# A change to a kernel

A Trainium2 kernel in raw Bass. Each change is traced through the code before it is run; then its result is given, and at the end why.

## The inputs

The reference program's inputs, by name, type and shape:

~~~text
x: float32 [12500, 256]
src: int32 [200000]
dst: int32 [200000]
L0_gnn_eps: float32 [1]
L0_gnn_W1: float32 [256, 512]
L0_gnn_b1: float32 [512]
L0_gnn_W2: float32 [512, 256]
L0_gnn_b2: float32 [256]
L0_gnn_gamma: float32 [256]
L0_gnn_beta: float32 [256]
L0_ffn_gate_w: float32 [256, 8]
L0_ffn_gate_b: float32 [8]
L0_ffn_w1: float32 [8, 256, 1024]
L0_ffn_b1: float32 [8, 1024]
L0_ffn_w2: float32 [8, 1024, 256]
L0_ffn_b2: float32 [8, 256]
~~~

## The kernel

This version passes the check below. Parts that the changes do not touch are left out, as marked.

~~~python
from contextlib import ExitStack
import numpy as np
import concourse.bass as bass
from concourse import mybir
ALU = mybir.AluOpType
ACT = mybir.ActivationFunctionType
AX = mybir.AxisListType
RMAX = bass.bass_isa.ReduceOp.max
F32 = mybir.dt.float32
F16 = mybir.dt.float16
I32 = mybir.dt.int32
U32 = mybir.dt.uint32
U8 = mybir.dt.uint8
P = 128
N = 12500
D = 256
NE = 200000
NX = 8
F = 1024
CAP = -(-5 * N // (4 * NX))
DK = D // P
# ... lines 22 to 24 left out
QT = 4
QN = QT * P
NQ = -(-N // QN)
NB = NQ * QT
ET = -(-NE // P)
EFULL = NE // P
ETAIL = NE - EFULL * P
GT = 8
RG = 4
NG = -(-ET // (GT * RG)) * RG
EP = NG * GT
PAD_DST = NB * P - QN + 255
SLOTS = QN * -(-CAP // QN)
# ... lines 38 to 44 stand in the diff
SKIP = float(1 << 24)
assert NQ % R5 == 0 and NG % RG == 0 and D == 2 * P and PAD_DST >= N
def walk(engine, stages, count, ring):
    def step(s):
        for stage, lag in stages:
            if 0 <= s - lag < count:
                stage(s - lag, (s - lag) % ring, (s - lag) // ring)
    for s in range(ring):
        step(s)
    with engine.Fori(1, count // ring - 1) as it:
        for j in range(ring):
            for stage, lag in stages:
                stage(it * ring + j - lag, (j - lag) % ring, it if j >= lag else it - 1)
    for s in range(count - ring, count + max(lag for _, lag in stages)):
        step(s)
def wait_count(engine, sem, value, register, step=1):
    if isinstance(value, int):
        engine.wait_ge(sem, value)
    else:
        engine.wait_ge(sem, register)
        engine.reg_add(register, register, step)
def counter(engine, name, start):
    register = engine.alloc_register(name)
    engine.reg_mov(register, start)
    return register
def at(q, n=1):
    return bass.ds(q * n, n)
def kernel_program(nc, x, src, dst, src_tail, dst_tail, eps, W1, b1, W2, b2, gamma, beta, gate_w, gate_b,
                   w1, xb1, w2, xb2, out):
    table = nc.dram_tensor("table", (NB * P, 2 * D), F16, kind="Internal").ap()
    buf = nc.dram_tensor("slot_rows", (NX * SLOTS, ROW), F32, kind="Internal").ap()
    with ExitStack() as whole:
        def keep(name, shape, dt):
            return whole.enter_context(nc.sbuf_tensor(name, shape, dt))
# ... lines 79 to 81 left out
        with ExitStack() as gnn:
            def hold(name, shape, dt):
                return gnn.enter_context(nc.sbuf_tensor(name, shape, dt))
            nodes = hold("nodes", [P, NQ, QT * D], F32)
            src_all = hold("src_all", [P, EP], I32)
            dst_all = hold("dst_all", [P, EP], F32)
            ctl = hold("ctl", [P, NG], I32)
            base = hold("base", [P, NB], F32)
            iota = hold("iota", [P, P], F16)
            stats = hold("stats", [P, DK, NQ * 6], F32)
# ... lines 92 to 97 left out
            stage_norm(nc, x, src, dst, src_tail, dst_tail, eps, W1, b1, W2, b2, gamma, beta, table,
                       ident, onesf, epsc, nodes, src_all, dst_all, ctl, base, iota, W1s, W2s, b1s, b2s, gam, bet)
            stage_edges(nc, table, buf, ident, nodes, src_all, dst_all, ctl, base, iota, stats, W1s, W2s, b1s, b2s)
            stage_route(nc, x, gate_w, gate_b, buf, out, ident, onesf, epsc, nodes, stats, gam, bet)
        stage_experts(nc, buf, w1, xb1, w2, xb2, out, ident)
def stage_norm(nc, x, src, dst, src_tail, dst_tail, eps, W1, b1, W2, b2, gamma, beta, table,
               ident, onesf, epsc, nodes, src_all, dst_all, ctl, base, iota, W1s, W2s, b1s, b2s, gam, bet):
    with ExitStack() as ctx:
        def sb(name, shape, dt):
            return ctx.enter_context(nc.sbuf_tensor(name, shape, dt))
        def sem(name):
            return ctx.enter_context(nc.semaphore(name))
        xin = sb("n_xin", [P, R5, QT, D], F32)
        pair = sb("n_pair", [P, R5, QT, 2 * D], F16)
        st = sb("n_st", [P, R5, QT, 6], F32)
        mv = sb("n_mv", [P, R5, QT, 2], F32)
        sd = sb("n_sd", [P, R5, QT], F32)
        off = sb("n_off", [P, R5, QT], F32)
        epsl = sb("n_epsl", [P, 1], F32)
        rsl = sb("n_rsl", [P, R5, QT], F32)
        selfs = sb("n_selfs", [P, 1], F32)
        epsb = sb("n_epsb", [P, 1], F32)
# ... lines 120 to 129 left out
        s_x = [sem(f"n_x{j}") for j in range(R5)]
        s_tab = [sem(f"n_tab{j}") for j in range(R5)]
        s_pad, s_src, s_dst, s_w, s_eps = sem("n_pad"), sem("n_src"), sem("n_dst"), sem("n_w"), sem("n_eps_in")
        s_self, s_epsc, s_const, s_id = sem("n_self"), sem("n_epsc"), sem("n_const"), sem("n_id")
        s_stat, s_var, s_std, s_rst, s_xn = sem("n_stat"), sem("n_var"), sem("n_std"), sem("n_rst"), sem("n_xn")
        s_hi, s_term, s_lo = sem("n_hi"), sem("n_term"), sem("n_lo")
        s_ext, s_all, s_rng = sem("n_ext_s"), sem("n_all"), sem("n_rng")
        with nc.Block() as block:
            @block.sync
            def _(sp):
                def load(q, j, rnd):
                    if not (isinstance(rnd, int) and rnd == 0):
                        sp.wait_ge(s_lo, q - R5 + 1)
                        sp.wait_ge(s_term, q - R5 + 1)
                    if isinstance(q, int) and q == NQ - 1:
                        sp.dma_start(xin[:, j, 0, :], x[q * QN:q * QN + P, :]).then_inc(s_x[j], 16)
                        sp.dma_start(xin[0:N - q * QN - P, j, 1, :], x[q * QN + P:N, :]).then_inc(s_x[j], 16)
                    else:
                        sp.dma_start(xin[:, j, :, :],
                                     x[at(q, QN), :].rearrange("(t p) d -> p t d", p=P)).then_inc(s_x[j], 16)
                def store(q, j, rnd):
                    sp.wait_ge(s_lo, q + 1)
                    sp.dma_start(table[at(q, QN), :].rearrange("(t p) d -> p t d", p=P),
                                 pair[:, j, :, :]).then_inc(s_tab[j], 16)
                sp.dma_start(epsb[:, :], eps.unsqueeze(0).broadcast_to((P, 1))).then_inc(s_eps, 16)
# ... lines 155 to 163 left out
                with sp.Fori(1, NQ // R5 - 1) as it:
                    for j in range(R5):
                        store(it * R5 + j - R5, j, it - 1)
                        load(it * R5 + j, j, it)
                for q in range(NQ - R5, NQ):
                    store(q - R5, q % R5, q // R5 - 1)
                    load(q, q % R5, q // R5)
                for q in range(NQ - R5, NQ):
                    store(q, q % R5, q // R5)
                for j in range(R5):
                    sp.wait_ge(s_tab[j], 16 * (NQ // R5))
                sp.wait_ge(s_src, 32)
            @block.gpsimd
# ... lines 177 to 183 stand in the diff
                nc.gpsimd.iota(base[:, :], pattern=[[P, NB]], base=0, channel_multiplier=0,
                               allow_small_or_imprecise_dtypes=True).then_inc(s_const, 1)
                nc.gpsimd.iota(iota[:, :], pattern=[[1, P]], base=0, channel_multiplier=0,
                               allow_small_or_imprecise_dtypes=True).then_inc(s_const, 1)
                pool.wait_ge(s_id, 1)
                nc.gpsimd.affine_select(out=ident[:, :], in_=ident[:, :], compare_op=ALU.not_equal, fill=1.0,
                                        base=0, pattern=[[-1, P]], channel_multiplier=1).then_inc(s_id, 1)
                def term(q, j, rnd):
                    wait_count(pool, s_xn, q + 1, normed)
                    nc.gpsimd.tensor_tensor(nodes[:, at(q), :].rearrange("p a b -> p (a b)"),
                                            xin[:, j, :, :].rearrange("p t d -> p (t d)"),
                                            selfs[:, 0:1].broadcast_to((P, QT * D)), ALU.mult).then_inc(s_term, 1)
                def extremes(q, j, rnd):
# ... lines 197 to 199 left out
                                                       ext[:, :, :].rearrange("p a g -> p (a g)"), P,
                                                       RMAX).then_inc(s_all, 1)
                normed = counter(pool, "n_normed", R5 + 1)
                pool.wait_ge(s_self, 1)
                walk(pool, [(term, 0), (extremes, 0)], NQ, R5)
                pool.wait_ge(s_id, 2)
                pool.wait_ge(s_const, 4)
            @block.scalar
            def _(act):
                act.dma_start(W1s[:, :, :], W1.rearrange("(k p) f -> p k f", p=P)).then_inc(s_w, 16)
                act.dma_start(W2s[:, :, :], W2.rearrange("(k p) f -> p k f", p=P)).then_inc(s_w, 16)
                with nc.allow_non_contiguous_dma(reason="small vectors"):
                    for tile, vector in ((b1s, b1), (b2s, b2), (gam, gamma), (bet, beta)):
# ... lines 213 to 219 stand in the diff
                    for t in range(QT):
                        ins = nc.scalar.activation(xin[:, j, t, :], xin[:, j, t, :], ACT.Identity,
                                                   bias=off[:, j, t:t + 1], scale=rsl[:, j, t:t + 1])
                    ins.then_inc(s_xn, 1)
# ... lines 224 to 238 stand in the diff
                    if isinstance(q, int) and q == NQ - 1:
                        dve.wait_ge(s_x[j], 16 * rnd + 32)
                    else:
                        dve.wait_ge(s_x[j], rnd * 16 + 16)
                    for t in range(QT):
                        ins = nc.vector.bn_stats(st[:, j, t, :], xin[:, j, t, :])
                    ins.then_inc(s_stat, 1)
                    wait_count(dve, s_stat, q + 1, stat_seen)
                    for t in range(QT):
                        ins = nc.vector.bn_aggr(mv[:, j, t, :], st[:, j, t, :])
                    ins.then_inc(s_var, 1)
                def norm(q, j, rnd):
                    dve.wait_ge(s_std, q + 1)
                    nc.vector.reciprocal(rsl[:, j, :], sd[:, j, :]).then_inc(s_rst, 1)
                    dve.wait_ge(s_rst, q * 2 + 1)
                    nc.vector.scalar_tensor_tensor(out=off[:, j, :], in0=mv[:, j, :, 0], scalar=-1.0,
# ... lines 255 to 263 stand in the diff
                    if q == 3:
                        dve.wait_ge(s_dst, 32)
                        nc.vector.tensor_copy(dst_all[:, :], dsti[:, :]).then_inc(s_rng, 1)
                        dve.wait_ge(s_rng, 1)
                        by_group = dst_all[:, :].rearrange("p (g t) -> p g t", t=GT)
                        nc.vector.tensor_reduce(low_of[:, :], by_group, AX.X, ALU.min).then_inc(s_ext, 1)
                        nc.vector.tensor_reduce(ext[:, 1, :], by_group, AX.X, ALU.max).then_inc(s_ext, 1)
                        dve.wait_ge(s_ext, 2)
                        nc.vector.tensor_scalar(ext[:, 0, :], low_of[:, :], -1.0, None, ALU.mult).then_inc(s_ext, 1)
                    if q == NQ - R5:
                        link = [1]
                        def then(ins):
# ... lines 276 to 279 left out
                        nc.vector.tensor_scalar(blki[:, 0, :], allx[:, 0, :], -1.0, None, ALU.mult).then_inc(s_rng, 1)
# ... lines 281 to 291 left out
                        then(nc.vector.tensor_scalar(packed[:, 0, :], blks[:, 1, :], 128.0, 128.0, ALU.mult, ALU.add))
                        then(nc.vector.scalar_tensor_tensor(out=packed[:, 1, :], in0=sfs[:, :], scalar=16384.0,
                                                            in1=packed[:, 0, :], op0=ALU.mult, op1=ALU.add))
                        nc.vector.tensor_tensor(ctl[:, :], packed[:, 1, :], blks[:, 0, :], ALU.add)
                walk(dve, [(stat, 0), (norm, 1), (low, 2), (ranges, 0)], NQ, R5)
def stage_edges(nc, table, buf, ident, nodes, src_all, dst_all, ctl, base, iota, stats, W1s, W2s, b1s, b2s):
    with ExitStack() as ctx:
        def sb(name, shape, dt):
            return ctx.enter_context(nc.sbuf_tensor(name, shape, dt))
        def psum(name, shape, dt):
            return ctx.enter_context(nc.psum_tensor(name, shape, dt))
        def sem(name):
            return ctx.enter_context(nc.semaphore(name))
# ... lines 305 to 313 stand in the diff
        zero = sb("e_zero", [P, ZR * ROW], F32)
        sums = psum("e_sums", [P, 2, 2 * D], F32)
        turned = psum("e_turned", [P, DK, QN], F32)
        up = psum("e_up", [P, 2, QN], F32)
        down = psum("e_down", [P, DK, QN], F32)
# ... lines 319 to 328 stand in the diff
            def _(sp):
                sp.wait_ge(s_zero, 1)
                with sp.Fori(0, NX * SLOTS // (P * ZR)) as c:
                    sp.wait_ge(s_got[0], c * (16 * GT) + 16 * GT)
                    sp.dma_start(buf[at(c, P * ZR), :].rearrange("(p r) d -> p (r d)", p=P),
                                 zero[:, :]).then_inc(s_zeroed, 16)
                sp.wait_ge(s_zeroed, 16 * (NX * SLOTS // (P * ZR)))
            @block.gpsimd
            def _(pool):
                free = pool.alloc_register("free")
                have = pool.alloc_register("have")
                pool.reg_mov(free, 1)
                pool.reg_mov(have, 1)
                nc.gpsimd.memset(zero[:, :], 0.0).then_inc(s_zero, 1)
                with pool.Fori(0, NG // RG) as it:
                    for r in range(RG):
                        pool.wait_ge(s_free, free)
                        pool.reg_add(free, free, 1)
                        nc.gpsimd.tensor_copy(idx[:, r, :], src_all[:, at(it * RG + r, GT)]).then_inc(s_idx, 1)
                        pool.wait_ge(s_idx, have)
                        pool.reg_add(have, have, 1)
                        for t in range(GT):
                            pool.indirect_dma_start(
                                got[:, r, t, :], None, table,
                                bass.IndirectOffsetOnAxis(ap=idx[:, r, t:t + 1], axis=0)).then_inc(s_got[r], 16)
            @block.tensor
            def _(pe):
                turn = pe.alloc_register("turn")
                done = pe.alloc_register("done")
# ... lines 358 to 370 stand in the diff
                            pe.wait_ge(s_mid, q * H1C + c - 1)
                        for k in range(DK):
                            ins = nc.tensor.matmul(up[:, c % 2, :], W1s[:, k, c * P:(c + 1) * P], hT[:, k, :],
                                                   start=(k == 0), stop=(k == DK - 1))
                        ins.then_inc(s_up, 1)
                    pe.wait_ge(s_mid, q * H1C + H1C)
                    for c in range(DK):
                        for k in range(H1C):
# ... lines 379 to 384 stand in the diff
                        first = pe.snap(word % 128)
                        end = pe.snap((word // 128) % 128)
                        whole = pe.snap(word // 16384)
                        pe.wait_ge(s_got[r], it * (16 * GT) + 16 * GT)
                        with pe.Fori(first, end):
                            half = pe.snap(turn) % 2
                            pe.wait_ge(s_hot, turn)
# ... lines 392 to 410 stand in the diff
                        nc.scalar.activation(mid[:, c, :], up[:, c % 2, :], ACT.Relu,
                                             bias=b1s[:, c:c + 1]).then_inc(s_mid, 1)
                    act.wait_ge(s_down, q + 1)
                    for c in range(DK):
                        nc.scalar.activation(
                            nodes[:, at(q), c * QN:(c + 1) * QN].rearrange("p a b -> p (a b)"), down[:, c, :],
                            ACT.Identity, bias=b2s[:, c:c + 1]).then_inc(s_h2, 1)
                with act.Fori(0, NQ) as q:
                    mlp(q)
            @block.vector
            def _(dve):
                turn = dve.alloc_register("turn")
                done = dve.alloc_register("done")
                last = dve.alloc_register("last")
                flushed = dve.alloc_register("flushed")
                dve.reg_mov(turn, 1)
# ... lines 427 to 442 stand in the diff
                with dve.Fori(0, NG // RG) as it:
                    for r in range(RG):
                        word = dve.value_load(ctl[0:1, at(it * RG + r)], min_val=0, max_val=1 << 20)
                        first = dve.snap(word % 128)
                        end = dve.snap((word // 128) % 128)
                        whole = dve.snap(word // 16384)
# ... lines 449 to 462 stand in the diff
                            half = dve.snap((dve.snap(turn) + 1) % 2)
# ... lines 464 to 491 stand in the diff
            return ctx.enter_context(nc.sbuf_tensor(name, shape, dt))
        def psum(name, shape, dt):
            return ctx.enter_context(nc.psum_tensor(name, shape, dt))
        def sem(name):
            return ctx.enter_context(nc.semaphore(name))
        bnv = sb("r_bnv", [P, DK, 2], F32)
        bns = sb("r_bns", [P, DK], F32)
        bnr = sb("r_bnr", [P, DK], F32)
        scale = sb("r_scale", [P, DK], F32)
        ms = sb("r_ms", [P, DK], F32)
        shift = sb("r_shift", [P, DK], F32)
        gw = sb("r_gw", [P, DK, NX], F32)
# ... lines 504 to 507 left out
        xin = sb("r_xin", [P, R5, QT, D], F32)
        row = sb("r_row", [P, R5, QT, ROW], F32)
        hbn = sb("r_hbn", [P, DK, QN], F32)
        xn = sb("r_xn", [P, QT, D], F32)
        xT = sb("r_xT", [P, DK, QN], F32)
        st = sb("r_st", [P, R5, QT, 6], F32)
        mv = sb("r_mv", [P, R5, QT, 2], F32)
        sd = sb("r_sd", [P, R5, QT], F32)
# ... lines 516 to 519 left out
        hot = sb("r_hot", [P, QT, NX], F32)
# ... lines 521 to 529 left out
        back = psum("r_back", [P, DK, QN], F32)
        logit = psum("r_logit", [P, QT, NX], F32)
        count = psum("r_count", [P, QT, NX], F32)
        s_gw, s_const, s_tri, s_rows, s_bn = sem("r_gw_s"), sem("r_const"), sem("r_tri_s"), sem("r_rows"), sem("r_bn")
        s_bnsd = sem("r_bnsd")
        s_x = [sem(f"r_x{j}") for j in range(R5)]
        s_out = [sem(f"r_out{j}") for j in range(R5)]
        s_scat = [sem(f"r_scat{j}") for j in range(R5)]
        s_hbn, s_turn, s_x2, s_var, s_std, s_rstd, s_xn, s_back, s_xT, s_logit = (
            sem("r_hbn_s"), sem("r_turn"), sem("r_x2_s"), sem("r_var"), sem("r_std"), sem("r_rstd"), sem("r_xn_s"),
            sem("r_back_s"), sem("r_xT_s"), sem("r_logit_s"))
        s_stat, s_hotv, s_hot, s_count, s_slotv, s_slot, s_node = (
            sem("r_stat"), sem("r_hotv"), sem("r_hot_s"), sem("r_count_s"), sem("r_slotv"), sem("r_slot_s"),
            sem("r_node_s"))
        with nc.Block() as block:
            @block.sync
            def _(sp):
                sp.dma_start(gw[:, :, :], gate_w.rearrange("(k p) e -> p k e", p=P)).then_inc(s_gw, 16)
                sp.dma_start(gb[:, :], gate_b.unsqueeze(0).broadcast_to((P, NX))).then_inc(s_gw, 16)
                def load(q, j, rnd):
                    if not (isinstance(rnd, int) and rnd == 0):
                        sp.wait_ge(s_x2, q - R5 + 1)
                    if isinstance(q, int) and q == NQ - 1:
                        sp.dma_start(xin[:, j, 0, :], x[q * QN:q * QN + P, :]).then_inc(s_x[j], 16)
                        sp.dma_start(xin[0:N - q * QN - P, j, 1, :], x[q * QN + P:N, :]).then_inc(s_x[j], 16)
                    else:
                        sp.dma_start(xin[:, j, :, :],
                                     x[at(q, QN), :].rearrange("(t p) d -> p t d", p=P)).then_inc(s_x[j], 16)
                def store(q, j, rnd):
                    sp.wait_ge(s_x2, q + 1)
                    if isinstance(q, int) and q == NQ - 1:
                        sp.dma_start(out[q * QN:q * QN + P, :], row[:, j, 0, 0:D]).then_inc(s_out[j], 16)
                        sp.dma_start(out[q * QN + P:N, :], row[0:N - q * QN - P, j, 1, 0:D]).then_inc(s_out[j], 16)
                    else:
                        sp.dma_start(out[at(q, QN), :].rearrange("(t p) d -> p t d", p=P),
                                     row[:, j, :, 0:D]).then_inc(s_out[j], 16)
                walk(sp, [(load, 0), (store, 3)], NQ, R5)
                for j in range(R5):
                    sp.wait_ge(s_out[j], 16 * (NQ // R5) + (16 if j == (NQ - 1) % R5 else 0))
            @block.gpsimd
            def _(pool):
                ready = counter(pool, "r_ready", R5 + 1)
                nc.gpsimd.memset(row[:, :, :, D + 3:D + 4], 0.0).then_inc(s_rows, 1)
                nc.gpsimd.memset(seen[:, :, :], 0.0).then_inc(s_const, 1)
                nc.gpsimd.iota(rev[:, :], pattern=[[-1, NX]], base=NX, channel_multiplier=0,
                               allow_small_or_imprecise_dtypes=True).then_inc(s_const, 1)
                nc.gpsimd.iota(node1[:, :], pattern=[[P, NB]], base=1, channel_multiplier=1,
                               allow_small_or_imprecise_dtypes=True).then_inc(s_const, 1)
                nc.gpsimd.affine_select(out=tri[:, :], in_=onesf[:, :], compare_op=ALU.is_ge, fill=0.0,
                                        base=0, pattern=[[1, P]], channel_multiplier=-1).then_inc(s_tri, 1)
                bound = pool.to_reg(NX * SLOTS - 1)
                def scatter(q, j, rnd):
                    wait_count(pool, s_slot, q + 1, ready)
                    for t in range(QT):
                        pool.indirect_dma_start(
                            buf, bass.IndirectOffsetOnAxis(ap=slots[:, j, t:t + 1], axis=0), row[:, j, t, :], None,
# ... lines 586 to 588 left out
                for j in range(R5):
                    pool.wait_ge(s_scat[j], 16 * QT * (NQ // R5))
            @block.tensor
            def _(pe):
                def turn(q, j, rnd):
# ... lines 594 to 600 left out
                    ins.then_inc(s_turn, 1)
# ... lines 602 to 610 left out
                def gate(q, j, rnd):
                    pe.wait_ge(s_xT, q + 1)
                    if not (isinstance(q, int) and q == 0):
                        pe.wait_ge(s_hot, q)
# ... lines 615 to 619 left out
                def counts(q, j, rnd):
                    pe.wait_ge(s_hot, q + 1)
# ... lines 622 to 630 left out
            def _(act):
                act.wait_ge(s_bn, 1)
                nc.scalar.activation(bns[:, :], bnv[:, :, 1], ACT.Sqrt, bias=epsc[:, 0:1]).then_inc(s_bnsd, 1)
                act.wait_ge(s_bn, 2)
                def norm(q, j, rnd):
                    if not (isinstance(q, int) and q == 0):
                        act.wait_ge(s_turn, q)
# ... lines 638 to 650 left out
                def std(q, j, rnd):
                    act.wait_ge(s_var, q + 1)
                    nc.scalar.activation(sd[:, j, :], mv[:, j, :, 1], ACT.Sqrt, bias=epsc[:, 0:1]).then_inc(s_std, 1)
                def columns(q, j, rnd):
# ... lines 655 to 657 left out
                    nc.scalar.activation(xT[:, :, :], back[:, :, :], ACT.Identity).then_inc(s_xT, 1)
                walk(act, [(columns, 3), (rows, 2), (norm, 0), (std, 1)], NQ, R5)
            @block.vector
            def _(dve):
# ... lines 662 to 667 left out
                nc.vector.tensor_tensor(scale[:, :], bnr[:, :], gam[:, :], ALU.mult).then_inc(s_node, 1)
                dve.wait_ge(s_node, 2)
                nc.vector.tensor_tensor(ms[:, :], bnv[:, :, 0], scale[:, :], ALU.mult).then_inc(s_node, 1)
                dve.wait_ge(s_node, 3)
                nc.vector.tensor_tensor(shift[:, :], bet[:, :], ms[:, :], ALU.subtract).then_inc(s_bn, 1)
# ... lines 673 to 676 left out
                def add(q, j, rnd):
                    dve.wait_ge(s_turn, q + 1)
# ... lines 679 to 685 left out
                    nc.vector.tensor_tensor(row[:, j, :, 0:D], turned[:, :, :], xin[:, j, :, :],
                                            ALU.add).then_inc(s_x2, 1)
# ... lines 688 to 690 left out
                    ins.then_inc(s_stat, 1)
                    wait_count(dve, s_stat, q + 1, stat_seen)
# ... lines 693 to 695 left out
                def norm(q, j, rnd):
                    dve.wait_ge(s_std, q + 1)
                    nc.vector.reciprocal(row[:, j, :, D], sd[:, j, :]).then_inc(s_rstd, 1)
# ... lines 699 to 702 left out
                def pick(q, j, rnd):
# ... lines 704 to 719 left out
                    nc.vector.tensor_tensor(hot[:, :, :], rev[:, :].unsqueeze(1).broadcast_to((P, QT, NX)),
                                            best[:, :].unsqueeze(2).broadcast_to((P, QT, NX)),
                                            ALU.is_equal).then_inc(s_hotv, 1)
# ... lines 723 to 725 left out
                    nc.vector.tensor_tensor(seen[:, QT, :], seen[:, QT - 1, :], hot[:, QT - 1, :],
                                            ALU.add).then_inc(s_hot, 1)
                def place(q, j, rnd):
# ... lines 729 to 733 left out
                    dve.wait_ge(s_hot, q + 1)
# ... lines 735 to 738 left out
                    nc.vector.tensor_scalar(over[:, :], pos[:, :], float(CAP), SKIP, ALU.is_gt,
                                            ALU.mult).then_inc(s_slotv, 1)
                    then(5, nc.vector.tensor_scalar(pad[:, :], node1[:, at(q, QT)], float(N), SKIP, ALU.is_gt,
                                                    ALU.mult))
                    nc.vector.tensor_scalar(row[:, j, :, D + 2], node1[:, at(q, QT)], 1.0, None,
                                            ALU.mult).then_inc(s_slotv, 1)
# ... lines 745 to 747 left out
                    nc.vector.tensor_tensor(slots[:, j, :], slot2[:, :], pad[:, :], ALU.add).then_inc(s_slot, 1)
                walk(dve, [(place, 4), (add, 1), (pick, 3), (norm, 1)], NQ, R5)
def stage_experts(nc, buf, w1, xb1, w2, xb2, out, ident):
    with ExitStack() as ctx:
        def sb(name, shape, dt):
            return ctx.enter_context(nc.sbuf_tensor(name, shape, dt))
        def psum(name, shape, dt):
            return ctx.enter_context(nc.psum_tensor(name, shape, dt))
        def sem(name):
            return ctx.enter_context(nc.semaphore(name))
        NS = NX * SG
        R8 = 2 * SG
        RR = 4
# ... lines 761 to 770 left out
        row = sb("x_row", [P, RR, QT, ROW], F32)
# ... lines 772 to 795 left out
        s_row = [sem(f"x_row{j}") for j in range(RR)]
        s_scat = [sem(f"x_scat{j}") for j in range(RR)]
        s_zero, s_first, s_groups, s_w, s_whi, s_split = (
            sem("x_zero"), sem("x_first"), sem("x_groups_s"), sem("x_w"), sem("x_whi"), sem("x_split"))
        s_xn, s_turn, s_xT, s_xlo, s_up, s_mid, s_mlo, s_down, s_exp, s_meta, s_yv, s_res = (
            sem("x_xn_s"), sem("x_turn"), sem("x_xT_s"), sem("x_xlo"), sem("x_up_s"), sem("x_mid_s"), sem("x_mlo"),
            sem("x_down_s"), sem("x_exp"), sem("x_meta"), sem("x_yv"), sem("x_res_s"))
# ... lines 803 to 821 left out
        with nc.Block() as block:
            @block.sync
            def _(sp):
# ... lines 825 to 833 left out
                def fetch(e, h):
                    sp.dma_start(w1f[:, :, :], w1[at(e), :, :].rearrange("a (k p) f -> p (a k) f", p=P)).then_inc(s_w, 16)
                    sp.dma_start(w2f[:, :, :], w2[at(e), :, :].rearrange("a (k p) d -> p (a k) d", p=P)).then_inc(s_w, 16)
                    with nc.allow_non_contiguous_dma(reason="small vector"):
                        sp.dma_start(b1f[:, :], xb1[at(e), :].rearrange("a (c p) -> p (a c)", p=P)).then_inc(s_w, 16)
                    sp.dma_start(b2s[:, h, :], xb2[at(e), :].broadcast_to((P, D))).then_inc(s_w, 16)
                def load(s, j, rnd):
                    if not (isinstance(s, int) and s < RR):
                        sp.wait_ge(s_res, s - RR + 1)
                    sp.dma_start(row[:, j % RR, :, :],
                                 buf[at(s, QN), :].rearrange("(t p) d -> p t d", p=P)).then_inc(s_row[j % RR], 16)
                with nc.allow_non_contiguous_dma(reason="one word of the first slot of each group"):
                    sp.dma_start(first_row[:, :, :], buf.rearrange("(e g n) d -> n e g d", g=SG, n=QN)[0:1, :, :, D + 2]
                                 ).then_inc(s_first, 16)
# ... lines 848 to 850 left out
            def _(pool):
# ... lines 852 to 855 left out
                def low_hidden(s, j, rnd):
                    def work():
                        if not (isinstance(s, int) and s < 2):
                            pool.wait_ge(s_down, s - 1)
                        for c in range(FC):
                            pool.wait_ge(s_mid, s * FC + c + 1)
                            nc.gpsimd.tensor_tensor(midl[:, j % 2, c, :], midf[:, c % MB, :], midh[:, j % 2, c, :],
                                                    ALU.subtract).then_inc(s_mlo, 1)
                    def skip():
                        if not (isinstance(s, int) and s == 0):
                            pool.wait_ge(s_mlo, s * FC)
                        pool.sem_inc(s_mlo, FC)
# ... lines 868 to 880 left out
            def _(pe):
# ... lines 882 to 884 left out
                def turn(s, j, rnd):
# ... lines 886 to 892 left out
                    ins.then_inc(s_turn, 1)
                def product_up(s, j, rnd):
                    h = j // SG
                    def work():
                        pe.wait_ge(s_split, expert(j, rnd) + 1)
                        pe.wait_ge(s_xlo, s + 1)
                        for c in range(FC):
                            cols = slice(c * P, (c + 1) * P)
                            if not (isinstance(s, int) and s == 0 and c < MB):
                                pe.wait_ge(s_mid, s * FC + c + 1 - MB)
# ... lines 903 to 906 left out
                            ins.then_inc(s_up, 1)
                    def skip():
                        if not (isinstance(s, int) and s == 0):
                            pe.wait_ge(s_up, s * FC)
                        pe.sem_inc(s_up, FC)
                    branch(ups, j, work, skip)
                def product_down(s, j, rnd):
                    h = j // SG
                    def work():
# ... lines 916 to 925 left out
                        ins.then_inc(s_down, 1)
                    def skip():
                        if not (isinstance(s, int) and s == 0):
                            pe.wait_ge(s_down, s)
                        pe.sem_inc(s_down, 1)
# ... lines 931 to 933 left out
            def _(act):
                take, branch = group_counts(act)
                mids = act.alloc_register("mids_word")
                def columns(s, j, rnd):
                    act.wait_ge(s_turn, s + 1)
                    if not (isinstance(s, int) and s < 2):
                        act.wait_ge(s_up, s * FC - FC)
                    nc.scalar.activation(xTh[:, j % 2, :, :], turned[:, :, :], ACT.Identity,
                                         scale=X_SCALE).then_inc(s_xT, 1)
                def expo(s, j, rnd):
# ... lines 944 to 946 left out
                    nc.scalar.activation(ex[:, :, :], row[:, j % RR, :, D + 4:ROW], ACT.Exp).then_inc(s_exp, 1)
                def hidden(s, j, rnd):
                    h = j // SG
                    def work():
                        if not (isinstance(s, int) and s < 2):
                            act.wait_ge(s_down, s - 1)
                        act.wait_ge(s_split, expert(j, rnd) + 1)
                        for c in range(FC):
                            act.wait_ge(s_up, s * FC + c + 1)
                            if not (isinstance(s, int) and s == 0 and c < MB):
                                act.wait_ge(s_mlo, s * FC + c + 1 - MB)
                            for m in (midf[:, c % MB, :], midh[:, j % 2, c, :]):
                                ins = nc.scalar.activation(m, up[:, c % MB, :], ACT.Relu, bias=b1s[:, h, c:c + 1],
                                                           scale=MID_SCALE / (X_SCALE * W_SCALE))
                            ins.then_inc(s_mid, 1)
                    def skip():
                        if not (isinstance(s, int) and s == 0):
                            act.wait_ge(s_mid, s * FC)
                        act.sem_inc(s_mid, FC)
                    branch(mids, j, work, skip)
                def split(s, j, rnd):
# ... lines 968 to 970 left out
                    if not (isinstance(s, int) and e == 1):
                        act.wait_ge(s_down, (e - 1) * SG)
# ... lines 973 to 981 left out
            def _(dve):
                dve.wait_ge(s_first, 16)
                nc.vector.tensor_scalar(taken[:, :, :], first_row[:, :, :], 0.5, None, ALU.is_gt).then_inc(s_groups, 1)
                dve.wait_ge(s_groups, 1)
                nc.vector.tensor_reduce(groups[:, :, :].rearrange("p a b -> p (a b)"), taken[:, :, :], AX.X,
                                        ALU.add).then_inc(s_groups, 1)
                dve.wait_ge(s_groups, 2)
                nc.vector.scalar_tensor_tensor(out=words[:, :], in0=groups[:, :, 1], scalar=8.0, in1=groups[:, :, 0],
                                               op0=ALU.mult, op1=ALU.add).then_inc(s_groups, 1)
                take, branch = group_counts(dve)
                ends = dve.alloc_register("ends_word")
                def norm(s, j, rnd):
                    dve.wait_ge(s_row[j % RR], landed(j, rnd) * 16)
                    if not (isinstance(s, int) and s == 0):
                        dve.wait_ge(s_turn, s)
# ... lines 997 to 1018 left out
                def meta(s, j, rnd):
# ... lines 1020 to 1022 left out
                    nc.vector.tensor_reduce(tot[:, :], ex[:, :, :], AX.X, ALU.add).then_inc(s_meta, 1)
# ... lines 1024 to 1079 left out
    ins, aps = {}, {}
# ... lines 1081 to 1087 left out
~~~

## The check

Each version is built for the chip and then run in the instruction-level simulator with its race detector on. The run must end, and the outputs must be finite and agree with the reference within bounds. A version can fail by a data race, a semaphore race, a deadlock, NaN or inf, wrong values, a read of memory that it has not written, or a refusal by the build. The simulator fills memory that was never written with NaN and refuses most reads of bytes that still belong to an earlier tile.

## Change 1, to the kernel above

~~~diff
--- before.py
+++ after.py
@@ -38,7 +38,6 @@
 SG = SLOTS // QN
 ROW = D + 12
 R5 = 5
-LOW = 2048.0
 X_SCALE, W_SCALE, MID_SCALE = 2.0 ** 10, 2.0 ** 8, 2.0 ** 4
 EPS = 1e-5
 BIG = 3.4028234663852886e38
@@ -177,7 +176,7 @@
             def _(pool):
                 nc.gpsimd.memset(src_all[:, EFULL:EP], 0).then_inc(s_pad, 1)
                 nc.gpsimd.memset(dsti[:, EFULL:EP], PAD_DST).then_inc(s_pad, 1)
-                nc.gpsimd.memset(epsl[:, :], EPS / LOW**2).then_inc(s_epsc, 1)
+                nc.gpsimd.memset(epsl[:, :], EPS / X_SCALE**2).then_inc(s_epsc, 1)
                 nc.gpsimd.memset(epsc[:, :], EPS).then_inc(s_const, 1)
                 nc.gpsimd.memset(ident[:, :], 0.0).then_inc(s_id, 1)
                 nc.gpsimd.memset(onesf[:, :], 1.0).then_inc(s_const, 1)
@@ -213,7 +212,7 @@
                         act.dma_start(tile[:, :], vector.rearrange("(c p) -> p c", p=P)).then_inc(s_w, 16)
                 def std(q, j, rnd):
                     act.wait_ge(s_var, q + 1)
-                    nc.scalar.activation(sd[:, j, :], mv[:, j, :, 1], ACT.Sqrt, scale=1.0 / LOW**2,
+                    nc.scalar.activation(sd[:, j, :], mv[:, j, :, 1], ACT.Sqrt, scale=1.0 / X_SCALE**2,
                                          bias=epsl[:, 0:1]).then_inc(s_std, 1)
                 def parts(q, j, rnd):
                     act.wait_ge(s_rst, q * 2 + 2)
@@ -224,15 +223,14 @@
                     if not (isinstance(rnd, int) and rnd == 0):
                         act.wait_ge(s_tab[j], rnd * 16)
                     act.wait_ge(s_xn, q + 1)
-                    nc.scalar.activation(pair[:, j, :, 0:D], xin[:, j, :, :], ACT.Identity,
-                                         scale=1.0 / LOW).then_inc(s_hi, 1)
+                    nc.scalar.activation(pair[:, j, :, 0:D], xin[:, j, :, :], ACT.Identity).then_inc(s_hi, 1)
                 act.wait_ge(s_epsc, 1)
                 walk(act, [(std, 0), (parts, 1)], NQ, R5)
                 act.wait_ge(s_w, 96)
             @block.vector
             def _(dve):
                 dve.wait_ge(s_eps, 16)
-                nc.vector.tensor_scalar(selfs[:, :], epsb[:, :], 1.0, 1.0 / LOW, ALU.add,
+                nc.vector.tensor_scalar(selfs[:, :], epsb[:, :], 1.0, 1.0 / X_SCALE, ALU.add,
                                         ALU.mult).then_inc(s_self, 1)
                 stat_seen = counter(dve, "n_stat_seen", R5 + 1)
                 def stat(q, j, rnd):
@@ -255,9 +253,8 @@
                                                    in1=rsl[:, j, :], op0=ALU.mult, op1=ALU.mult).then_inc(s_rst, 1)
                 def low(q, j, rnd):
                     dve.wait_ge(s_hi, q + 1)
-                    nc.vector.scalar_tensor_tensor(
-                        out=pair[:, j, :, D:2 * D], in0=pair[:, j, :, 0:D], scalar=-LOW, in1=xin[:, j, :, :],
-                        op0=ALU.mult, op1=ALU.add).then_inc(s_lo, 1)
+                    nc.vector.tensor_tensor(pair[:, j, :, D:2 * D], xin[:, j, :, :], pair[:, j, :, 0:D],
+                                            ALU.subtract).then_inc(s_lo, 1)
                 def ranges(q, j, rnd):
                     if not isinstance(q, int):
                         return
@@ -305,9 +302,7 @@
         ZR = 8
         got = sb("e_got", [P, RG, GT, 2 * D], F16)
         idx = sb("e_idx", [P, RG, GT], I32)
-        rel = sb("e_rel", [P, GT], F16)
         hot = sb("e_hot", [P, 2, GT, P], F16)
-        part = sb("e_part", [P, D], F32)
         hrow = sb("e_hrow", [P, QT, D], F32)
         hT = sb("e_hT", [P, DK, QN], F32)
         mid = sb("e_mid", [P, H1C, QN], F32)
@@ -319,10 +314,10 @@
         s_flush = sem("e_flush")
         s_free, s_idx, s_zero, s_zeroed = sem("e_free"), sem("e_idx_s"), sem("e_zero_s"), sem("e_zeroed")
         s_got = [sem(f"e_got{r}") for r in range(RG)]
-        s_rel, s_hot, s_sum, s_part, s_add = sem("e_rel_s"), sem("e_hot_s"), sem("e_sum"), sem("e_part_s"), sem("e_add")
-        s_hrow, s_turn, s_hT, s_up, s_mid, s_down, s_h2, s_stat = (
+        s_hot, s_sum, s_add = sem("e_hot_s"), sem("e_sum"), sem("e_add")
+        s_hrow, s_turn, s_hT, s_up, s_mid, s_down, s_h2 = (
             sem("e_hrow_s"), sem("e_turn"), sem("e_hT_s"), sem("e_up_s"), sem("e_mid_s"), sem("e_down_s"),
-            sem("e_h2"), sem("e_stat"))
+            sem("e_h2"))
         blocks_of = nodes[:, :, :].rearrange("p q (t d) -> p (q t) d", d=D)
         with nc.Block() as block:
             @block.sync
@@ -358,13 +353,15 @@
                 pe.reg_mov(turn, 1)
                 pe.reg_mov(done, 0)
                 pe.sem_inc(s_free, RG)
-                def mlp(q):
+                pe.sem_inc(s_turn, 1)
+                def transposes(q):
                     pe.wait_ge(s_hrow, q + 1)
                     for k in range(DK):
                         for t in range(QT):
                             ins = nc.tensor.transpose(turned[:, k, t * P:(t + 1) * P],
                                                       hrow[:, t, k * P:(k + 1) * P], ident[:, :])
                     ins.then_inc(s_turn, 1)
+                def products(q):
                     pe.wait_ge(s_hT, q + 1)
                     for c in range(H1C):
                         if c >= 2:
@@ -379,6 +376,9 @@
                             ins = nc.tensor.matmul(down[:, c, :], W2s[:, k, c * P:(c + 1) * P], mid[:, k, :],
                                                    start=(k == 0), stop=(k == H1C - 1))
                     ins.then_inc(s_down, 1)
+                def quad(number):
+                    return nc.s_assert_within(number, 0, NQ - 1,
+                                              skip_runtime_bounds_check_because="stage_norm packs it")
                 with pe.Fori(0, NG // RG) as it:
                     for r in range(RG):
                         word = pe.value_load(ctl[0:1, at(it * RG + r)], min_val=0, max_val=1 << 20)
@@ -392,19 +392,25 @@
                             pe.wait_ge(s_add, turn)
                             pe.reg_add(turn, turn, 1)
                             for t in range(GT):
-                                ins = nc.tensor.matmul(sums[:, half, :], hot[:, half, t, :], got[:, r, t, :],
-                                                       start=(t == 0), stop=(t == GT - 1))
+                                for part in range(2):
+                                    ins = nc.tensor.matmul(sums[:, half, 0:D], hot[:, half, t, :],
+                                                           got[:, r, t, part * D:(part + 1) * D],
+                                                           start=(t == 0 and part == 0),
+                                                           stop=(t == GT - 1 and part == 1))
                             ins.then_inc(s_sum, 1)
                         pe.wait_ge(s_sum, turn)
                         pe.sem_inc(s_free, 1)
                         with pe.If(pe.snap(done) < whole):
-                            with pe.Fori(done, whole) as quad_no:
-                                mlp(nc.s_assert_within(quad_no, 0, NQ - 1, skip_runtime_bounds_check_because="stage_norm packs it"))
+                            with pe.Fori(done, whole) as number:
+                                with pe.If(number > 0):
+                                    products(quad(pe.snap(number - 1)))
+                                transposes(quad(number))
                         pe.reg_mov(done, whole)
+                products(NQ - 1)
             @block.scalar
             def _(act):
                 def mlp(q):
-                    act.wait_ge(s_turn, q + 1)
+                    act.wait_ge(s_turn, q + 2)
                     nc.scalar.activation(hT[:, :, :], turned[:, :, :], ACT.Identity).then_inc(s_hT, 1)
                     for c in range(H1C):
                         act.wait_ge(s_up, q * H1C + c + 1)
@@ -427,16 +433,21 @@
                 dve.reg_mov(done, 0)
                 dve.reg_mov(last, 0)
                 dve.reg_mov(flushed, 1)
-                nc.vector.memset(sums[:, :, :], 0.0).then_inc(s_sum, 1)
+                nc.vector.memset(sums[:, :, 0:D], 0.0).then_inc(s_sum, 1)
                 dve.wait_ge(s_sum, 1)
                 dve.sem_inc(s_add, 1)
-                def add_sums(half, b, s_first, s_second, first_count):
+                def add_sums(half, b):
                     row = blocks_of[:, b, :].rearrange("p a d -> p (a d)")
-                    nc.vector.scalar_tensor_tensor(
-                        out=part[:, :], in0=sums[:, half, D:2 * D], scalar=1.0 / LOW, in1=row,
-                        op0=ALU.mult, op1=ALU.add).then_inc(s_first, 1)
-                    dve.wait_ge(s_first, first_count)
-                    return nc.vector.tensor_tensor(row, sums[:, half, 0:D], part[:, :], ALU.add).then_inc(s_second, 1)
+                    return nc.vector.scalar_tensor_tensor(out=row, in0=sums[:, half, 0:D], scalar=1.0 / X_SCALE,
+                                                          in1=row, op0=ALU.mult, op1=ALU.add)
+                def batch_stats(q, width=QN):
+                    dve.wait_ge(s_h2, q * DK + DK)
+                    for c in range(DK):
+                        nc.vector.bn_stats(stats[:, c, at(q, 6)], nodes[:, at(q), c * QN:c * QN + width].rearrange(
+                            "p a b -> p (a b)"))
+                def quad(number):
+                    return nc.s_assert_within(number, 0, NQ - 1,
+                                              skip_runtime_bounds_check_because="stage_norm packs it")
                 def block_no(register):
                     return at(nc.s_assert_within(dve.snap(register), 0, NB - 1,
                                                  skip_runtime_bounds_check_because="stage_norm packs it"))
@@ -449,14 +460,14 @@
                         with dve.Fori(first, end) as number:
                             half, other = dve.snap(dve.snap(turn) % 2), dve.snap((dve.snap(turn) + 1) % 2)
                             b, before = block_no(number), block_no(last)
-                            nc.vector.tensor_scalar(rel[:, :], dst_all[:, at(it * RG + r, GT)], base[:, b],
-                                                    None, ALU.subtract).then_inc(s_rel, 1)
-                            dve.wait_ge(s_rel, turn)
-                            nc.vector.tensor_tensor(
-                                hot[:, half, :, :], iota[:, :].unsqueeze(1).broadcast_to((P, GT, P)),
-                                rel[:, :].unsqueeze(2).broadcast_to((P, GT, P)), ALU.is_equal).then_inc(s_hot, 1)
+                            nc.vector.scalar_tensor_tensor(
+                                out=hot[:, half, :, :],
+                                in0=dst_all[:, at(it * RG + r, GT)].unsqueeze(2).broadcast_to((P, GT, P)),
+                                scalar=base[:, b], in1=iota[:, :].unsqueeze(1).broadcast_to((P, GT, P)),
+                                op0=ALU.subtract, op1=ALU.is_equal).then_inc(s_hot, 1)
                             dve.wait_ge(s_sum, turn)
-                            add_sums(other, before, s_part, s_add, turn)
+                            dve.wait_ge(s_add, turn)
+                            add_sums(other, before).then_inc(s_add, 1)
                             dve.reg_mov(last, number)
                             dve.reg_add(turn, turn, 1)
                         with dve.If(dve.snap(done) < whole):
@@ -464,28 +475,21 @@
                             before = block_no(last)
                             dve.wait_ge(s_sum, turn)
                             dve.wait_ge(s_add, turn)
-                            add_sums(half, before, s_flush, s_flush, flushed)
-                            dve.reg_add(flushed, flushed, 1)
+                            add_sums(half, before).then_inc(s_flush, 1)
                             dve.wait_ge(s_flush, flushed)
                             dve.reg_add(flushed, flushed, 1)
+                            nc.vector.memset(sums[:, :, 0:D], 0.0)
                             with dve.Fori(done, whole) as number:
-                                q = nc.s_assert_within(number, 0, NQ - 1,
-                                                       skip_runtime_bounds_check_because="stage_norm packs it")
+                                q = quad(number)
+                                dve.wait_ge(s_turn, q + 1)
                                 nc.vector.tensor_scalar(hrow[:, :, :].rearrange("p t d -> p (t d)"),
                                                         nodes[:, at(q), :].rearrange("p a b -> p (a b)"),
                                                         1.0, None, ALU.mult).then_inc(s_hrow, 1)
-                                dve.wait_ge(s_turn, q + 1)
-                            nc.vector.memset(sums[:, :, :], 0.0)
+                                with dve.If(number > 1):
+                                    batch_stats(quad(dve.snap(number - 2)))
                         dve.reg_mov(done, whole)
-                with dve.Fori(0, NQ - 1) as q:
-                    dve.wait_ge(s_h2, q * DK + DK)
-                    for c in range(DK):
-                        nc.vector.bn_stats(stats[:, c, at(q, 6)],
-                                           nodes[:, at(q), c * QN:(c + 1) * QN].rearrange("p a b -> p (a b)"))
-                dve.wait_ge(s_h2, NQ * DK)
-                for c in range(DK):
-                    nc.vector.bn_stats(stats[:, c, (NQ - 1) * 6:NQ * 6],
-                                       nodes[:, NQ - 1, c * QN:c * QN + N - (NQ - 1) * QN])
+                batch_stats(NQ - 2)
+                batch_stats(NQ - 1, N - (NQ - 1) * QN)
 def stage_route(nc, x, gate_w, gate_b, buf, out, ident, onesf, epsc, nodes, stats, gam, bet):
     with ExitStack() as ctx:
         def sb(name, shape, dt):
~~~

### Trace

1. The hunks, in order.
 - Constants: `LOW` goes and `X_SCALE` = 1024 replaces it.
 - `stage_norm` Pool and ACT: `epsl`, the Sqrt scale, and the scale on `pair[..., 0:D]`.
 - `stage_norm` DVE: `selfs`, and `low` becomes a subtract.
 - `stage_edges` buffers: `rel`, `part`, `s_rel`, `s_part` and `s_stat` go.
 - PE: `mlp` is split into `transposes` and `products`, with a pre-increment of `s_turn`. The high and low halves now accumulate in `sums[:, half, 0:D]`, and products run one quad late.
 - ACT: waits `s_turn` at q + 2.
 - DVE: `add_sums` is one instruction, `batch_stats` moves into the quad loop, `hot` is one instruction, the `sums` memset moves ahead of the hrow loop, and `s_flush` counts one per flush.

2. Scales. `sd` becomes std/1024, so `rsl` is 1024/std and `xin` holds 1024·n. A normalised value over 256 columns is at most about 16, so the high half is at most about 16400, inside fp16. The low half is `xin` minus the high half, at most a few units. `sums` holds 1024 times the edge sum and `add_sums` multiplies by 1/1024. `selfs` = (1+eps)/1024 matches. The stale rows of the last quad hold 1024·n from an earlier round and are normalised again to finite values. The arithmetic closes.

3. One-hot. `scalar_tensor_tensor` reads `dst_all` (fp32, broadcast), a `[P,1]` scalar `base[:, b]` and `iota` (fp16), and writes fp16. All are SBUF operands on VectorE and start at partition 0. The integers are exact in fp32. Legal and correct.

4. Accumulation. Per turn there are 16 matmuls of 256 columns into one bank. Only `t == 0 and part == 0` starts the group and only the last stops it. The Trainium skill's PSUM page says the first clears the bank's bits and the others add. Each half of `sums` is 2 KiB, one bank, so the two halves never share one. Columns D to 2D are neither written nor read now. Closed.

5. Turn counters. The initial memset makes `s_sum` 1 and `sem_inc` makes `s_add` 1. Turn 1: DVE writes `hot[:, 1]`, waits `s_sum` 1 and `s_add` 1, and adds `sums[:, 0]`, which is zero. PE waits `s_hot` 1 and `s_add` 1, writes half 1, and `s_sum` becomes 2. Turn 2: DVE writes `hot[:, 0]`, waits `s_sum` 2 and adds half 1. At turn 3 `hot[:, 1]` is rewritten, and `s_sum` ≥ 2 was seen at turn 2, so matmul 1 has finished with it. `s_add` ≥ n at turn n covers the earlier add to the same row.

6. MLP pipeline. `s_turn` starts at 1. DVE for q = 0 waits 1; PE transposes 0 and it becomes 2; ACT waits q + 2 = 2. For q = 1, DVE waits 2, so `hrow` is free. PE runs products(0), which waits `s_hT` 1, so ACT has read `turned` before transposes(1) overwrites it. ACT copies `hT` for q = 1 after its own `s_down` wait for q = 0. Products(24) runs after the loop. A middle trip, q = 12: `batch_stats(10)` waits `s_h2` 22, from products(10), which PE ran ahead of transposes(11), already observed through `s_turn` ≥ 13. No cycle. The last calls cover 23 and 24, with width 12500 − 24·512 = 212.

7. `s_flush`: one increment per flush, with `flushed` 1, 2, 3. The wait precedes the hrow reads and the memset, so the flush's own read of `sums` is over before the memset.

8. The moved memset. Old order: hrow loop, memset, then at the next turn `rel` with `s_rel` and `dve.wait_ge(s_rel, turn)`, then `hot`, then the add. That `s_rel` wait came from an instruction queued behind the memset. New order: `nc.vector.memset(sums[:, :, 0:D], 0.0)` with no increment, the hrow copy, perhaps `bn_stats`, then the next turn's `hot`, two waits and `add_sums(other, before)`, which reads `sums[:, other, 0:D]`. Does any wait after the memset depend on it?

9. Test with numbers. Suppose the flush comes with `turn` = n. It waits `s_sum` ≥ n and `s_add` ≥ n before the memset. The hrow loop for a single quad q waits `s_turn` ≥ q + 1, set by transposes(q − 1), from an earlier hrow, or for q = 0 by `pe.sem_inc(s_turn, 1)`. `batch_stats(q − 2)` waits for ACT results of an earlier quad. The next Fori trip still has `turn` = n, so `dve.wait_ge(s_sum, turn)` and `dve.wait_ge(s_add, turn)` ask for n again, both met before the memset issued. DVE never waits on `s_hot` or `s_hrow`. No semaphore on this path follows the memset.

10. Is the path reached? There are 16 edges per node, about 8192 per quad against 1024 per group, if destinations are spread and ordered. Then a flush happens about every eight groups and covers one quad. With two quads, the second's `s_turn` wait would cover the memset through the first hrow; with one it does not. The lines that form `ctl` are partly left out, but 25 quads over about 196 groups make single-quad flushes the common case.

11. Does queue order suffice on VectorE? The Trainium skill's VectorE page says the DRAIN does not make a same-engine read-after-write safe and that a semaphore is needed; on hardware one intervening DVE op also removed the stale read. Here hrow and `hot` intervene, so silicon may well return zeros. The check's race detector judges ordering, however, and the new code itself places `dve.wait_ge(s_add, turn)` between two adds that also have `hot` between them. Whether `value_load` or the loop branches count as an order is not shown.

12. PE's write after the memset: matmul n waits `s_hot` n, incremented by `hot` behind the memset on the same FIFO engine, so that pair is ordered by the later completion. The other half, read by DVE at turn n, is the exposed one.

13. Remaining places. `nodes` written by ACT for q follows products(q), which follows the hrow read. The `stats` writes end with the block. The new `pe.sem_inc(s_turn, 1)` precedes every transpose through the hrow wait, so no wait can be met by the wrong increment.

14. Weighing. Values, counters and deadlock close. The one open fault is the memset of `sums` followed by a DVE read with no wait between, because the removed `s_rel` wait carried that order. It recurs after nearly every single-quad flush. The forecast is a data race on `sums`, moderated by the chance that in-order DVE execution with intervening instructions is accepted.

Verdict before the run: it fails with a data race (chance of passing: 37 in 100).

### Result

The version failed with a data race.

~~~text
RaceCondition: Single-core race (core 0)
READ(e_sums) without proper synchronization with prior op WRITE(e_sums) which is DVE instruction #389, but this READ is only synchronized with DVE instructions through #388.
Prior Instruction I-2425 : DVE Memset out=[dt.float32@e_sums_set:[[1024, 128], [512, 2], [1, 256]]] mode=Const constant=0 
Current Instruction I-1886 : DVE TensorScalarPtr out=[dt.float32@nodes_set:R[DVE_tmp_1884][[25600, 128], [1, 256]]] in=[dt.float32@e_sums_set:R[DVE_tmp_1895][[1024, 128], [1, 256]], 0.0009765625, dt.float32@nodes_set:R[DVE_tmp_1884][[25600, 128], [1, 256]]] op0=AluOpType.mult reverse0=False op1=AluOpType.add reverse1=False apply_transpose=False is_tensor_scalar_addr=False is_scalar_tensor_tensor=True is_tensor_tensor_scan=False negate_second_output=False  update:S[e_add]++1
~~~

## Why change 1 failed

Another version passed the same check. Against the failing version:

~~~diff
--- before.py
+++ after.py
@@ -351,7 +351,9 @@
                 turn = pe.alloc_register("turn")
                 done = pe.alloc_register("done")
                 pe.reg_mov(turn, 1)
+                made = pe.alloc_register("made")
                 pe.reg_mov(done, 0)
+                pe.reg_mov(made, 0)
                 pe.sem_inc(s_free, RG)
                 pe.sem_inc(s_turn, 1)
                 def transposes(q):
@@ -403,7 +405,8 @@
                         with pe.If(pe.snap(done) < whole):
                             with pe.Fori(done, whole) as number:
                                 with pe.If(number > 0):
-                                    products(quad(pe.snap(number - 1)))
+                                    products(quad(pe.snap(made)))
+                                    pe.reg_add(made, made, 1)
                                 transposes(quad(number))
                         pe.reg_mov(done, whole)
                 products(NQ - 1)
@@ -431,7 +434,9 @@
                 flushed = dve.alloc_register("flushed")
                 dve.reg_mov(turn, 1)
                 dve.reg_mov(done, 0)
+                measured = dve.alloc_register("measured")
                 dve.reg_mov(last, 0)
+                dve.reg_mov(measured, 0)
                 dve.reg_mov(flushed, 1)
                 nc.vector.memset(sums[:, :, 0:D], 0.0).then_inc(s_sum, 1)
                 dve.wait_ge(s_sum, 1)
@@ -478,7 +483,7 @@
                             add_sums(half, before).then_inc(s_flush, 1)
                             dve.wait_ge(s_flush, flushed)
                             dve.reg_add(flushed, flushed, 1)
-                            nc.vector.memset(sums[:, :, 0:D], 0.0)
+                            nc.vector.memset(sums[:, :, 0:D], 0.0).then_inc(s_flush, 1)
                             with dve.Fori(done, whole) as number:
                                 q = quad(number)
                                 dve.wait_ge(s_turn, q + 1)
@@ -486,7 +491,10 @@
                                                         nodes[:, at(q), :].rearrange("p a b -> p (a b)"),
                                                         1.0, None, ALU.mult).then_inc(s_hrow, 1)
                                 with dve.If(number > 1):
-                                    batch_stats(quad(dve.snap(number - 2)))
+                                    batch_stats(quad(dve.snap(measured)))
+                                    dve.reg_add(measured, measured, 1)
+                            dve.wait_ge(s_flush, flushed)
+                            dve.reg_add(flushed, flushed, 1)
                         dve.reg_mov(done, whole)
                 batch_stats(NQ - 2)
                 batch_stats(NQ - 1, N - (NQ - 1) * QN)
~~~

The changed flush clears both halves with `nc.vector.memset(sums[:, :, 0:D], 0.0)`, which increments nothing. The next trip through the edge loop runs `add_sums(other, before).then_inc(s_add, 1)`, which reads `sums[:, other, 0:D]`. In that trip the only waits before it are `dve.wait_ge(s_sum, turn)` and `dve.wait_ge(s_add, turn)`, and the flush had already waited for those values with the same `turn`. The hrow loop's `s_turn` wait, for a single quad, depends on an earlier hrow or, for q = 0, on `pe.sem_inc(s_turn, 1)`. So the read is ordered only through instruction #388, while the memset I-2425 is #389; the reader I-1886 is that add, with `update:S[e_add]++1`.

In the passing kernel the memset stood last in the flush, and the next turn's `rel` write and `dve.wait_ge(s_rel, turn)` came after it; the change deleted both.

The repair adds `.then_inc(s_flush, 1)` to the memset and, after the hrow loop, `dve.wait_ge(s_flush, flushed)` with its `reg_add`. That is a real order. The other lines put the counters `made` and `measured` in place of `number - 1` and `number - 2`; they hold the same values and touch no access to `sums`.

The deciding rule is the message's, and the Trainium skill's VectorE page agrees that the DRAIN after each DVE op does not make a same-engine read-after-write safe. That page also measured one intervening DVE op as removing the stale read; here hrow and `hot` intervene, so harm on a chip is unclear (not run).

The trace in hindsight. Steps 8 and 9 decided it: the removed `s_rel` wait, and two waits whose values were already met.

Step 10 rested on left-out lines and a guess about how destinations spread, for how often a flush covers one quad. Step 11 left open whether `value_load` or the loop branches count as an order; the message answers that they do not, since the read is synchronized only through #388. Step 12's claim about PE's write was not reported, and the failing run settles nothing there.

To carry over. When a change deletes an instruction together with its semaphore wait, list every earlier write on that engine which the wait also ordered, and check that a later reader still waits, directly or through another engine's waits, on an increment made by that write or by a later compute instruction of that engine, or has an explicit drain in between.
